# A change to a kernel

A Trainium2 kernel in raw Bass. Each change is traced through the code before it is run; then its result is given, and at the end why.

## The inputs

From the reference program:

~~~python
kernel_name = 'mk_flamingo_gated_d1_seqx_r4_f5d648'
~~~

The reference program's inputs, by name, type and shape:

~~~text
x: float32 [4, 512, 256]
ctx_2048: float32 [4, 512, 512]
g_xattn: float32 [1]
g_ffn: float32 [1]
L0_xattn_w_qkv: float32 [768, 256]
L0_xattn_w_proj: float32 [256, 256]
L0_xattn_b_proj: float32 [256]
L0_ffn_router_w: float32 [256, 8]
L0_ffn_w1: float32 [8, 256, 1024]
L0_ffn_w2: float32 [8, 1024, 256]
L0_ffn_bias: float32 [1, 1, 256]
~~~

## The kernel

This version passes the check below. Parts that the changes do not touch are left out, as marked.

~~~python
from contextlib import ExitStack
import concourse.bass as bass
from concourse import mybir
ALU = mybir.AluOpType
ACT = mybir.ActivationFunctionType
F32 = mybir.dt.float32
F32R = mybir.dt.float32r
BF16 = mybir.dt.bfloat16
U32 = mybir.dt.uint32
I32 = mybir.dt.int32
AX_X = mybir.AxisListType.X
P = 128
B, T, C = 4, 512, 256
H, D = 16, 16
TC = 512
NKEY = TC + T
KT = NKEY // P
QT = T // P
G, HG = 4, 4
NGROUP = B * G
E, F, TOPK = 8, 1024, 2
EW = 32
NTOK = B * T
CAP = NTOK // E
SLOTS = TOPK * CAP
NSLOT = E * SLOTS
ROW = C + TOPK + 1
NPART = 3
PAIRS = [(0, 0), (0, 1), (0, 2), (1, 0), (1, 1), (2, 0)]
KROWS = len(PAIRS) * D
AROWS = KROWS + NPART
EPS = 1e-5
ROOT_SEED = 1597463007.0
NEWTON = 3
NORM_LINKS = 7 + 3 * NEWTON
NOBODY = 1 << 20
DROPPED = 1 << 16
SLOTS_PER_GROUP = 16
STEPS = NGROUP * SLOTS_PER_GROUP
PERIOD = G * SLOTS_PER_GROUP
LEAD = 24
TURN = PERIOD - LEAD
UNITS_AFTER = {B - 2: (2, 2, 2, 2, 2), B - 1: (2, 2, 2, 4, 4)}
NP = 4
# ... lines 45 to 69 left out
ROUTE_AT = {7: ["attn_t0"], 8: ["attn_t1"], 10: ["proj0"], 11: ["stats0"], 12: ["proj1"],
# ... lines 71 to 74 left out
LAST_EARLY = {STEPS - 23: "last_t0", STEPS - 19: "last_proj0", STEPS + 2: "last_proj_2", STEPS + 6: "last_proj_3"}
LAST_ROUTE_AT = {7: ["last_t1"], 8: ["last_proj1", "variance"] + ["newton"] * NEWTON + ["norm0", "norm1"],
                 9: ["last_x1_t"], 10: ["router", "router_t", "softmax", "top2", "expert_of", "ranks", "scatter"]}
SHARED = ("last_t0", "last_t1", "turn_out", "turn_max", "attn_t0", "attn_t1", "proj0", "proj1", "x1_t0", "x1_t1", "router", "router_t",
          "ranks")
TURNS = 2 * G + 9
class Tally:
    def __init__(self):
        self.n, self.reg, self.per = 0, None, 0
    def step(self, m=1):
        self.n += m
    def at(self, d=0):
        return self.n + d if self.reg is None else self.reg * self.per + (self.n + d)
    def begin(self, reg, per):
        self.reg, self.per, self.n0 = reg, per, self.n
    def end(self, turns):
        assert self.n - self.n0 == self.per, (self.n - self.n0, self.per)
        self.n, self.reg = self.n0 + self.per * turns, None
def build(nc, x_in, ctx_kT, ctx_v, g_x, g_f, w_qkvT, w_projT, b_proj, router_w, w1, w2, bias, out):
    stack = ExitStack()
    phase1 = ExitStack()
    phase2 = ExitStack()
    def sb(name, shape, dt, where=stack):
        return where.enter_context(nc.sbuf_tensor(name, shape, dt))
    def sem(name):
        return stack.enter_context(nc.semaphore(name))
    with stack:
# ... lines 102 to 108 left out
        tanh_g = sb("tanh_g", [P, 2], F32)
        b_row = sb("b_row", [P, C], F32)
        bias_row = sb("bias_row", [P, C], F32)
        x_sb = sb("x_sb", [P, B * QT, C], F32)
# ... lines 113 to 115 left out
        meanvar = sb("meanvar", [P, B * QT, 2], F32)
        rstd = sb("rstd", [P, B * QT], F32)
        var = sb("var", [P, B * QT], F32)
        held_p = sb("held_p", [P, 10], F32)
        held = sb("held", [P, 2], F32)
# ... lines 121 to 127 left out
        o_natT = sb("o_natT", [P, 2, T], F32, phase1)
        w_p = sb("w_p", [P, 2, C], F32, phase1)
        w_r = sb("w_r", [P, 2, EW], F32, phase1)
        lgT = sb("logits_T", [P, P], F32, phase1)
        xd = sb("xd", [P, QT, ROW], F32, phase1)
        x1T = sb("x1T", [P, 2, T], F32, phase1)
        rden = sb("rden", [P, QT, HG], F32, phase1)
        mx = sb("mx", [P, 2, SLOTS_PER_GROUP], F32, phase1)
        neg_m = sb("neg_m", [SLOTS_PER_GROUP, P], F32, phase1)
        neg_parts = sb("neg_parts", [SLOTS_PER_GROUP, NPART, P], BF16, phase1)
        lmax = sb("lmax", [P, QT], F32, phase1)
        lshift = sb("lshift", [P, QT, E], F32, phase1)
        lexp = sb("lexp", [P, QT, E], F32, phase1)
# ... lines 141 to 146 left out
        hot_sum = sb("hot_sum", [P, TOPK * E], F32, phase1)
        carry = sb("carry", [P, TOPK * E], BF16, phase1)
        pos = sb("pos", [P, QT, TOPK * E], F32, phase1)
        over = sb("over", [P, QT, TOPK * E], F32, phase1)
        slot_f = sb("slot_f", [P, QT, TOPK], F32, phase1)
        slot_u = sb("slot_u", [P, QT, TOPK], U32, phase1)
        parts = sb("parts", [P, NPART, 4, T], BF16, phase1)
        c_parts = sb("c_parts", [P, NPART, 2, T], BF16, phase1)
        empty = sb("empty", [P, ROW], F32, phase1)
        with ExitStack() as early:
            xn = sb("xn", [P, QT, C], F32, early)
            xnT = sb("xnT", [P, 2, T], F32, early)
            w_qkv = sb("w_qkv", [P, 2, 3 * C], F32, early)
            qk = sb("qk", [P, 4, T], F32, early)
            ctxk = sb("ctxk", [P, 2, T], F32, early)
        pexp = [sb(f"pexp{i}", [P, HG, T], F32, phase1) for i in range(NP)]
        phase1.close()
        w1_p = [[sb(f"w1_{h}0", [P, 2, F], F32R, phase2) for h in ("hi", "lo")]]
        w2_p = [[sb(f"w2_{h}0", [P, F // P, C], F32R, phase2) for h in ("hi", "lo")]]
        w1_raw.append(sb("w1_raw1", [P, 2, F], F32, phase2))
        w2_raw.append(sb("w2_raw1", [P, F // P, C], F32, phase2))
# ... lines 168 to 176 left out
        ps = stack.enter_context(nc.psum_tensor("ps", [P, 8, 512], F32))
        q_dram = nc.dram_tensor("q_parts", (B, NPART, C, T), BF16, kind="Internal").ap()
        k_dram = nc.dram_tensor("k_parts", (B, NPART, C, NKEY), BF16, kind="Internal").ap()
        slot_dram = nc.dram_tensor("slot_rows", (NSLOT, ROW), F32, kind="Internal").ap()
        chain_v, chain_p = sem("chain_v"), sem("chain_p")
# ... lines 182 to 189 left out
        parts_done, cparts_done = [sem("q_parts_done"), sem("k_parts_done")], sem("cparts_done")
        parts_out, cparts_out = [sem("q_parts_stored"), sem("k_parts_stored")], sem("cparts_stored")
        xb_done = sem("xb_done")
# ... lines 193 to 196 left out
        st_ready, exp_done = sem("scores_ready"), sem("exp_done")
        pv_done, o_copied = sem("pv_done"), sem("o_copied")
        v_set = sem("v_set")
        misc_ready, misc_free = sem("misc_ready"), sem("misc_free")
        shift_done = sem("shift_parts_done")
        x1_done, xd_done = sem("x1_done"), sem("xd_done")
        last_ready, x1T_done = sem("last_ready"), sem("x1T_done")
        lexp_done, hot_done, slot_done = sem("lexp_done"), sem("hot_done"), sem("slot_done")
        res_done, res_out, scattered = sem("residual_done"), sem("residual_stored"), sem("scattered")
        w_raw_in = [sem(f"w_raw_in{i}") for i in range(2)]
        xe_in = [sem(f"xe_in{i}") for i in range(2)]
        xeT_ready, xeT_done = sem("xeT_ready"), sem("xeT_done")
        w_hi, w1_lo, w2_lo = sem("w_hi"), sem("w1_lo"), sem("w2_lo")
# ... lines 210 to 212 left out
        xd_free = sem("xd_free")
        def bank(i, n=1):
            return ps[:, i, :] if n == 1 else ps[:, i:i + n, :]
        def pieces(x):
            flat = x[:, :, :].rearrange("p a b -> p (a b)")
            return [flat[:, 0:F], flat[:, F:2 * F]]
        def scores_bank(c, j):
            return bank(j if c > STEPS - LEAD and c % 2 else 4 + j)
        MISC = bank(7)
        SPE = SLOTS // P
        FT = F // P
        def run_steps(eng, steps, tallies, turn=TURN):
            steps(0, turn)
            with eng.Fori(0, B - 1) as i:
                for t, per in tallies:
                    t.begin(i, per)
                steps(turn, turn + PERIOD, i)
                for t, per in tallies:
                    t.end(B - 1)
            steps(turn + PERIOD * (B - 1), STEPS + PERIOD)
# ... lines 233 to 236 left out
            def load_ctxk(b):
                sp.wait_ge(cparts_done, b + 1)
                sp.dma_start(ctxk[:, :, :], ctx_kT[b].rearrange("(m p) t -> p m t", p=P)).then_inc(ctxk_in, 16)
            def store_ctx(b):
                sp.wait_ge(cparts_done, b + 2)
                for i in range(NPART):
                    sp.dma_start(k_dram[b, i, :, 0:TC].rearrange("(m p) t -> p m t", p=P),
                                 c_parts[:, i, :, :]).then_inc(cparts_out, 16)
                if b + 1 < B:
                    load_ctxk(b + 1)
            def store_qk(b):
                for half, dram in enumerate((q_dram[b], k_dram[b, :, :, TC:NKEY])):
                    sp.wait_ge(parts_done[half], b + 2)
                    for i in range(NPART):
                        sp.dma_start(dram[i].rearrange("(m p) t -> p m t", p=P),
                                     parts[:, i, 2 * half:2 * half + 2, :]).then_inc(parts_out[half], 16)
            def wait_stored(b):
                sp.wait_ge(cparts_out, 3 * 16 * (b + 2))
                for half in range(2):
                    sp.wait_ge(parts_out[half], 3 * 16 * (b + 2))
            def fill_slots(piece):
                n = NSLOT // P // 4
                sp.wait_ge(empty_done, 1)
                sp.dma_start(slot_dram.rearrange("(n p) c -> p n c", p=P)[:, piece * n:(piece + 1) * n, :],
                             empty[:, :].rearrange("p (o c) -> p o c", o=1).to_broadcast([P, n, ROW])) \
                    .then_inc(empty_out, 16)
            def shift_rows(g):
                sp.wait_ge(shift_done, shifts.at())
                for i in range(NPART):
                    sp.dma_start(q6[KROWS + i:KROWS + i + 1, HG * g:HG * (g + 1), :]
                                 .rearrange("o h (q t) -> o (h q) t", t=P),
                                 neg_parts[:, i, :]).then_inc(shift_in[g], 16)
            def load_weights(e, k):
                sp.dma_start(w1_raw[k][:, :, :], w1[bass.ds(e, 1)].rearrange("a (k p) f -> p (a k) f", p=P)) \
                    .then_inc(w_raw_in[k], 16)
                sp.dma_start(w2_raw[k][:, :, :], w2[bass.ds(e, 1)].rearrange("a (k p) c -> p (a k) c", p=P)) \
                    .then_inc(w_raw_in[k], 16)
            def load_rows(e, k):
                sp.dma_start(xe[k][:, :, :], slot_dram[bass.ds(e * SLOTS, SLOTS), :]
                             .rearrange("(s p) c -> p s c", p=P)).then_inc(xe_in[k], 16)
            def load_group(b, g):
                for r, (pq, pk) in enumerate(PAIRS):
                    sp.dma_start(q6[r * D:(r + 1) * D, HG * g:HG * (g + 1), :],
                                 q_dram[bass.ds(b, 1), pq, HG * D * g:HG * D * (g + 1), :]
                                 .rearrange("a (h d) t -> d (a h) t", d=D)).then_inc(qk_in[g], 16)
                    sp.dma_start(k6[r * D:(r + 1) * D, HG * g:HG * (g + 1), :],
                                 k_dram[bass.ds(b, 1), pk, HG * D * g:HG * D * (g + 1), :]
                                 .rearrange("a (h d) t -> d (a h) t", d=D)).then_inc(qk_in[g], 16)
# ... lines 285 to 323 left out
            def steps(c0, c1, i=0):
                for c in range(c0, c1):
                    for what, n in steps_at(c):
                        if what == "scores":
                            st.step(2)
                        elif what == "load":
                            sp.wait_ge(st_ready, st.at(-4))
                            load_group(i + n // G, n % G)
                        elif what == "turn_max":
                            shifts.step()
                            shift_rows(n % G)
# ... lines 335 to 341 left out
            def reload(n, k):
                sp.wait_ge(w1_lo, n * 2 + 2)
                sp.wait_ge(w2_lo, n * 2 + 2)
                load_weights(n + 2, k)
                sp.wait_ge(y_done, (n + 1) * SPE + 2)
                load_rows(n + 2, k)
# ... lines 348 to 352 left out
        def _(pool):
            link_n = Tally()
            def link(ins):
                ins.then_inc(chain_p, 1)
                link_n.step()
                pool.wait_ge(chain_p, link_n.at())
            def touch(k):
                return pool.tensor_tensor(held_p[:, k:k + 1], held_p[:, 9:10], held_p[:, 9:10], ALU.mult)
            def hold(k):
                touch(k).then_inc(chain_p, 1)
                link_n.step()
            def copy(dst, src):
                names = {2: "p (a) -> p a", 3: "p (a b) -> p a b", 4: "p (a b c) -> p a b c"}[len(src.shape)]
                units = {k: 1 for k in "abc"[:len(src.shape) - 2]}
                one = held_p[0:src.shape[0], 9:10].rearrange(names, **units)
                return pool.tensor_tensor(dst, src, one.to_broadcast(list(src.shape)), ALU.mult)
            def spread(row, n):
                return row[:, :].rearrange("p (o c) -> p o c", o=1).to_broadcast([P, n, C])
# ... lines 371 to 391 left out
            def batch(b):
                pool.wait_ge(ctxk_in, (b + 1) * 16)
                pool.wait_ge(cparts_out, (b + 1) * (3 * 16))
                link(copy(c_parts[:, 0], ctxk[:, :, :]))
                link(pool.tensor_tensor(ctxk[:, :, :], ctxk[:, :, :], c_parts[:, 0], ALU.subtract))
                link(copy(c_parts[:, 1], ctxk[:, :, :]))
                pool.tensor_tensor(c_parts[:, 2], ctxk[:, :, :], c_parts[:, 1], ALU.subtract) \
                    .then_inc(cparts_done, 1)
            pv, turn, rt = Tally(), Tally(), Tally()
            def set_v(b, g):
                for half in range(2):
                    ins = copy(
                        v_ones[:, half * QT:(half + 1) * QT, HG * g:HG * (g + 1), 0:D],
                        v_stash[:, half, bass.ds(b, 1), :, HG * D * g:HG * D * (g + 1)]
                        .rearrange("p o t (h d) -> p (o t) h d", d=D))
                ins.then_inc(v_set, 1)
            def cut_max():
                pool.wait_ge(misc_free, turn.at())
                link(copy(neg_parts[:, 0, :], neg_m[:, :]))
                link(pool.tensor_tensor(neg_m[:, :], neg_m[:, :], neg_parts[:, 0, :], ALU.subtract))
                link(copy(neg_parts[:, 1, :], neg_m[:, :]))
                pool.tensor_tensor(neg_parts[:, 2, :], neg_m[:, :], neg_parts[:, 1, :], ALU.subtract) \
                    .then_inc(shift_done, 1)
            def last_part(b):
                pool.wait_ge(middle_done, b + 1)
                pool.tensor_tensor(parts[:, 2, 0:2, :], qk[:, 0:2, :], parts[:, 1, 0:2, :], ALU.subtract) \
                    .then_inc(parts_done[0], 1)
# ... lines 419 to 437 left out
            pool.wait_ge(xn_done, B)
            pool.tensor_tensor(x_sb[:, :, :], x_sb[:, :, :], spread(b_row, B * QT), ALU.add).then_inc(xb_done, 1)
            def cut_w1(n, k):
                for j, (lo, raw, hi) in enumerate(zip(pieces(w1_p[k][1]), pieces(w1_raw[k]), pieces(w1_p[k][0]))):
                    pool.wait_ge(w_hi, n * 4 + (j + 1))
                    pool.tensor_tensor(lo, raw, hi, ALU.subtract).then_inc(w1_lo, 1)
            def steps(c0, c1, i=0):
                for c in range(c0, c1):
                    for what, n in steps_at(c):
                        if what in SHARED:
                            turn.step()
                        if what == "norm1" and c >= STEPS:
                            cut_w1(0, 0)
                        if what == "values":
                            pv.step()
                        elif what == "set_v":
                            pool.wait_ge(pv_done, pv.at(-1 - 2 * KT))
                            set_v(i + n // G, n % G)
                        elif what == "turn_max":
                            pool.wait_ge(shift_in[(n - 1) % G], (i + ((n - 1) // G + 1)) * (16 * NPART))
                            cut_max()
                        elif what == "scatter":
                            rt.step()
                            pool.wait_ge(empty_out, 4 * 16)
                            pool.wait_ge(slot_done, rt.at())
                            hold(0)
                            for t in range(QT):
                                for k in range(TOPK):
                                    pool.indirect_dma_start(
                                        out=slot_dram, out_offset=bass.IndirectOffsetOnAxis(
                                            ap=slot_u[:, t, k:k + 1], axis=0),
                                        in_=xd[:, t, :], in_offset=None,
                                        bounds_check=NSLOT - 1, oob_is_err=False).then_inc(scattered, 16)
                            pool.wait_ge(xd_done, rt.at())
                            rows = x_sb[:, bass.ds(i * QT + n * QT, QT), :]
                            pool.tensor_tensor(rows, rows, spread(bias_row, QT), ALU.add).then_inc(res_done, 1)
                            pool.wait_ge(res_done, rt.at())
                            hold(1)
                            pool.dma_start(out[bass.ds(i * T + n * T, T), :].rearrange("(q p) c -> p q c", p=P),
                                           rows).then_inc(res_out, 16)
                            pool.wait_ge(scattered, rt.at() * (QT * TOPK * 16))
                            touch(2).then_inc(xd_free, 1)
            run_steps(pool, steps, [(pv, G * KT), (turn, TURNS), (rt, 1), (link_n, 3 * G + 2)])
            def add_rows(n, k):
                pool.wait_ge(tok_done, n + 1)
                link(touch(8))
                for s in range(SPE):
                    pool.wait_ge(y_done, n * SPE + (s + 3))
                    hold(3 + s)
                    pool.indirect_dma_start(
                        out=out, out_offset=bass.IndirectOffsetOnAxis(ap=tok_u[k][:, s:s + 1], axis=0),
                        in_=y_sb[k][:, s, :], in_offset=None, bounds_check=NTOK - 1, oob_is_err=False,
                        compute_op=ALU.add).then_inc(added, 16)
                pool.wait_ge(added, n * (SPE * 16) + SPE * 16)
                touch(7).then_inc(rows_added, 1)
# ... lines 493 to 503 left out
        @block.scalar
        def _(act):
            act.sem_inc(qkv_out, 6)
            act.sem_inc(h_out, 4)
            act.wait_ge(gate_in, 32)
            act.activation(tanh_g[:, :], gates[:, :], ACT.Tanh).then_inc(gates_done, 1)
            st, kt_n, turn, oc, rt, tmax = (Tally() for _ in range(6))
            def evict(dst, scale=1.0, src=MISC):
                turn.step()
                act.wait_ge(misc_ready, turn.at())
                return act.activation(dst, src, ACT.Copy, scale=scale).then_inc(misc_free, 1)
            def cut_high(n, k):
                act.wait_ge(w_raw_in[k], (n - k) * 16 + 32)
                for raw, part in ((w1_raw, w1_p), (w2_raw, w2_p)):
                    for hi, src in zip(pieces(part[k][0]), pieces(raw[k])):
                        act.activation(hi, src, ACT.Copy).then_inc(w_hi, 1)
            def turn_max():
                tmax.step()
                evict(neg_m[:, :], -1.0, MISC[0:SLOTS_PER_GROUP, 0:P])
            def project(b, last=False):
                for k in range(2):
                    act.wait_ge(xnT_ready, b * 2 + (k + 1))
                    act.activation(xnT[:, k, :], bank(6 + k), ACT.Copy).then_inc(xnT_done, 1)
                for j in range(2):
                    act.wait_ge(qkv_ready, b * 6 + (j + 1))
                    act.activation(v_stash[:, 1, bass.ds(b, 1), 2 * j:2 * j + 2, :].rearrange("p o t c -> p (o t c)"),
                                   bank(6 + j), ACT.Copy).then_inc(qkv_out, 1)
                for m in range(4):
                    if m % 2 == 0:
# ... lines 533 to 536 left out
                    act.activation(qk[:, m, :], bank(4 + m % 2), ACT.Copy, scale=scale)
                    act.activation(parts[:, 0, m, :], bank(4 + m % 2), ACT.Copy, scale=scale).then_inc(qkv_out, 1)
                    if m == 2:
                        act.wait_ge(high_done, b + 1)
                        act.activation(parts[:, 1, 0:2, :], qk[:, 0:2, :], ACT.Copy).then_inc(middle_done, 1)
                        if last:
                            turn_max()
# ... lines 544 to 546 left out
            def steps(c0, c1, i=0):
                for c in range(c0, c1):
                    for what, n in steps_at(c):
                        if what == "scores":
                            kt, pair = c % SLOTS_PER_GROUP // 2, c % 2
                            buf = pexp[kt % NP]
                            if pair == 0:
                                kt_n.step()
                                if c >= 2 * NP:
                                    act.wait_ge(pv_done, kt_n.at(-NP))
                            for j in range(2):
                                st.step()
                                act.wait_ge(st_ready, st.at())
                                act.activation(buf[:, 2 * pair + j, :], scores_bank(c, j), ACT.Exp).then_inc(exp_done, 1)
                        elif what == "copy_out":
                            oc.step()
                            act.wait_ge(pv_done, oc.at() * KT)
                            act.wait_ge(misc_ready, turn.at())
                            act.activation(o_t[:, :], bank(6), ACT.Copy).then_inc(o_copied, 1)
                        elif what == "turn_max":
                            act.wait_ge(shift_done, tmax.at())
                            turn_max()
                        elif what in ("attn_t0", "attn_t1"):
                            evict(o_natT[:, int(what[-1]), :])
                        elif what in ("last_t0", "last_t1"):
                            evict(o_natT[:, int(what[-1]), :])
                        elif what in ("x1_t0", "x1_t1"):
                            evict(x1T[:, int(what[-1]), :])
                        elif what == "router":
                            evict(lgT[:, :], src=MISC[:, 0:P])
                        elif what == "last_x1_t":
                            act.wait_ge(last_ready, 3)
                            act.activation(x1T[:, 0, :], bank(4), ACT.Copy).then_inc(x1T_done, 1)
                        elif what in SHARED:
                            turn.step()
                        elif what == "softmax":
                            rt.step()
                            act.wait_ge(misc_free, turn.at())
                            act.activation(lexp[:, :, :], lshift[:, :, :], ACT.Exp).then_inc(lexp_done, 1)
                        if what == "last_t1":
                            cut_high(0, 0)
            for half in range(2):
                act.wait_ge(parts_done[half], B + 1)
            act.wait_ge(cparts_done, B + 1)
            run_steps(act, steps, [(st, 2 * PERIOD), (kt_n, G * KT), (turn, TURNS), (oc, G), (rt, 1), (tmax, G)])
            def hidden(n):
                for f in range(FT):
                    act.wait_ge(h_ready, n * FT + (f + 1))
                    act.wait_ge(hid_done, n * FT + (f + 1))
                    act.activation(hid[:, f % 4, :], bank(2 + f % 4), ACT.Gelu_apprx_tanh).then_inc(h_out, 1)
                    act.wait_ge(h_out, n * FT + (f + 5))
                    act.activation(hid_p[0][:, f, :], hid[:, f % 4, :], ACT.Copy).then_inc(hhi_done, 1)
            hidden(0)
            with act.Fori(0, (E - 2) // 2) as j:
# ... lines 601 to 607 left out
        def _(dve):
            link_n = Tally()
            def link(ins):
                ins.then_inc(chain_v, 1)
                link_n.step()
                dve.wait_ge(chain_v, link_n.at())
            def hold():
                dve.tensor_copy(held[:, 0:1], held[:, 1:2]).then_inc(chain_v, 1)
                link_n.step()
            def x_row(b, t):
                return x_sb[:, bass.ds(b * QT + t, 1), :].rearrange("p o c -> p (o c)")
            def moments(slots, row):
                for t in slots:
                    ins = dve.bn_stats(stats[:, t, :], row(t))
                return ins
            def variance(slots):
                hold()
                for t in slots:
                    ins = dve.bn_aggr(meanvar[:, t, :], stats[:, t, :])
                link(ins)
                at = slice(slots[0], slots[-1] + 1)
                link(dve.tensor_scalar(var[:, at], meanvar[:, at, 1], EPS, None, ALU.add))
                link(dve.tensor_scalar(rstd[:, at].bitcast(I32), var[:, at].bitcast(I32), -0.5, ROOT_SEED,
                                       ALU.mult, ALU.add))
            def newton(slots):
                at = slice(slots[0], slots[-1] + 1)
                link(dve.scalar_tensor_tensor(out=root_t[:, at], in0=rstd[:, at], scalar=-0.5, in1=rstd[:, at],
                                              op0=ALU.mult, op1=ALU.mult))
                link(dve.tensor_tensor(root_t[:, at], root_t[:, at], var[:, at], ALU.mult))
                link(dve.scalar_tensor_tensor(out=rstd[:, at], in0=root_t[:, at], scalar=1.5, in1=rstd[:, at],
                                              op0=ALU.add, op1=ALU.mult))
            def normalise(dst, b, tiles, slot=0):
                for t in tiles:
                    ins = dve.tensor_scalar(dst[:, t, 0:C], x_row(b, t), meanvar[:, slot + t, 0:1],
                                            rstd[:, slot + t:slot + t + 1], ALU.subtract, ALU.mult)
                return ins
            def norms_of(slots):
                link(moments(slots, lambda t: x_sb[:, t, :]))
                variance(slots)
                for _ in range(NEWTON):
                    newton(slots)
            def cut_q(b):
                dve.wait_ge(qkv_out, b * 6 + 10)
                dve.tensor_tensor(qk[:, 0:2, :], qk[:, 0:2, :], parts[:, 0, 0:2, :], ALU.subtract) \
                    .then_inc(high_done, 1)
            def cut_k(b):
                dve.wait_ge(qkv_out, b * 6 + 12)
                x = qk[:, 2:4, :]
                link(dve.tensor_tensor(x, x, parts[:, 0, 2:4, :], ALU.subtract))
                link(dve.tensor_copy(parts[:, 1, 2:4, :], x))
                dve.tensor_tensor(parts[:, 2, 2:4, :], x, parts[:, 1, 2:4, :], ALU.subtract) \
                    .then_inc(parts_done[1], 1)
            unit, turn, rt = Tally(), Tally(), Tally()
            def row_max(u):
                unit.step()
                dve.wait_ge(s_ready, unit.at())
                group, j = u // SLOTS_PER_GROUP, u % SLOTS_PER_GROUP
                dve.reduce_max(mx[:, group % 2, j:j + 1], bank(2 * (u % 2), 2).rearrange("p a t -> p (a t)"),
                               AX_X).then_inc(max_done, 1)
            def normalise_next(b):
                for t in range(QT):
                    slot = b * QT + t
                    ins = dve.tensor_scalar(xn[:, t, :], x_row(b, t), at_slot(meanvar[:, :, 0], slot),
                                            at_slot(rstd, slot), ALU.subtract, ALU.mult)
                ins.then_inc(xn_done, 1)
            def at_slot(x, slot):
                return x[:, bass.ds(slot, 1)]
            def next_batch(b):
                dve.wait_ge(xnT_ready, (b + 1) * 2)
                normalise_next(b + 1)
# ... lines 678 to 705 left out
            def wait_turn():
                turn.step()
                dve.wait_ge(misc_ready, turn.at())
            def per_row(x, n, shape):
                return x.rearrange("p (q o) -> p q o", o=1).to_broadcast(shape)
            def steps(c0, c1, i=0):
                for c in range(c0, c1):
                    for what, n in steps_at(c):
                        if what == "max":
                            row_max(n)
                        elif what == "turn_out":
# ... lines 717 to 719 left out
                            g = n % G
                            dve.tensor_tensor(
                                o_nat[:, :, HG * D * g:HG * D * (g + 1)].rearrange("p q (h d) -> p q h d", d=D),
                                o4[:, :, :, 0:D],
                                rden[:, :, :].rearrange("p q (h o) -> p q h o", o=1).to_broadcast([P, QT, HG, D]),
                                ALU.mult).then_inc(misc_free, 1)
                        elif what in ("proj0", "proj1"):
                            wait_turn()
                            j = int(what[-1])
                            rows = x_sb[:, bass.ds((i + n) * QT + 2 * j, 2), :].rearrange("p o c -> p (o c)")
                            dve.wait_ge(xb_done, 1)
                            dve.scalar_tensor_tensor(out=rows, in0=MISC, scalar=tanh_g[:, 0:1], in1=rows,
                                                     op0=ALU.mult, op1=ALU.add).then_inc(misc_free, 1)
                        elif what == "last_proj1":
                            for j in range(2):
                                rows = x_sb[:, n * QT + 2 * j:n * QT + 2 * j + 2, :]
                                dve.wait_ge(last_ready, j + 1)
                                link(dve.scalar_tensor_tensor(out=rows, in0=bank(2 - 2 * j, 2)[:, :, 0:C], scalar=tanh_g[:, 0:1], in1=rows,
                                                              op0=ALU.mult, op1=ALU.add))
# ... lines 739 to 741 left out
                        elif what == "last_x1_t":
                            dve.wait_ge(last_ready, 4)
                            dve.tensor_copy(x1T[:, 1, :], bank(5)).then_inc(x1T_done, 1)
                            cut_w2(0, 0, 0)
                            cut_w2(0, 0, 1)
                        elif what in ("stats0", "stats1"):
                            dve.wait_ge(misc_free, turn.at())
                            hold()
                            half = int(what[-1])
                            ins = moments(range(2 * half, 2 * half + 2), lambda t: x_row(i + n, t))
                            if half:
                                link(ins)
                        elif what == "variance":
                            variance(range(QT))
                        elif what == "newton":
                            newton(range(QT))
                        elif what == "norm0":
                            rt.step()
                            dve.wait_ge(xd_free, rt.at())
                            normalise(xd, i + n, (0, 1))
                        elif what == "norm1":
                            normalise(xd, i + n, (2, 3)).then_inc(x1_done, 1)
                        elif what == "router_t":
                            wait_turn()
                            lg = MISC[:, 0:P].rearrange("p (q e) -> p q e", e=EW)[:, :, 0:E]
                            link(dve.tensor_reduce(lmax[:, :], lg, AX_X, ALU.max))
                            dve.tensor_tensor(lshift[:, :, :], lg, per_row(lmax[:, :], E, [P, QT, E]),
                                              ALU.subtract).then_inc(misc_free, 1)
                        elif what == "top2":
                            dve.wait_ge(lexp_done, rt.at())
                            link(dve.tensor_reduce(lsum[:, :], lexp[:, :, :], AX_X, ALU.add))
                            link(dve.reciprocal(lsum[:, :], lsum[:, :]))
# ... lines 774 to 794 left out
                        elif what == "ranks":
# ... lines 796 to 800 left out
                            dve.tensor_scalar(over[:, :, :], rk, float(CAP), float(DROPPED), ALU.is_ge, ALU.mult) \
                                .then_inc(misc_free, 1)
                            link(dve.tensor_reduce(hot_sum[:, :], hot[:, :, :].rearrange("p q n -> p n q"),
                                                   AX_X, ALU.add))
                            dve.wait_ge(misc_free, turn.at())
                            dve.tensor_tensor(carry[:, :], carry[:, :], hot_sum[:, :], ALU.add)
                            link(dve.tensor_tensor(pos[:, :, :], pos[:, :, :], over[:, :, :], ALU.add))
# ... lines 808 to 812 left out
                            turn.step()
            def cut_w2(n, k, j):
                dve.wait_ge(w_hi, n * 4 + (j + 3))
                dve.tensor_tensor(pieces(w2_p[k][1])[j], pieces(w2_raw[k])[j], pieces(w2_p[k][0])[j],
                                  ALU.subtract).then_inc(w2_lo, 1)
            turn.step()
            run_steps(dve, steps, [(unit, PERIOD), (turn, TURNS), (rt, 1),
                                   (link_n, G + NORM_LINKS + 1 + 8 + 4)])
            def cut_rows(n, k):
                for c in range(2):
                    dve.wait_ge(xeT_ready, n * 2 + (c + 1))
                    link(dve.tensor_copy(xeT[0][:, c, :], bank(c)))
                    dve.tensor_tensor(xeT[1][:, c, :], bank(c), xeT[0][:, c, :], ALU.subtract).then_inc(xeT_done, 1)
                dve.wait_ge(rows_added, n + 1)
                dve.tensor_copy(tok_u[k][:, :], xe[k][:, :, ROW - 1]).then_inc(tok_done, 1)
            def results(n, k):
                for s in range(SPE):
                    dve.wait_ge(y_ready, n * SPE + (s + 1))
                    w = C + s * P // CAP
                    dve.tensor_scalar(y_sb[k][:, s, :], bank(6 + s % 2)[:, 0:C], xe[k][:, s, w:w + 1], None,
                                      ALU.mult).then_inc(y_done, 1)
            def hidden(n, k, first=False):
                for f in range(FT):
                    dve.wait_ge(hhi_done, n * FT + (f + 1))
                    dve.tensor_tensor(hid_p[1][:, f, :], hid[:, f % 4, :], hid_p[0][:, f, :], ALU.subtract) \
                        .then_inc(hid_done, 1)
                    if f in (1, 3) and not first:
                        cut_w2(n, k, f // 2)
            cut_rows(0, 0)
            hidden(0, 0, first=True)
            def expert(n, k):
                cut_rows(n, k)
                results(n - 1, 1 - k)
                hidden(n, k)
# ... lines 847 to 854 left out
        def _(pe):
# ... lines 856 to 858 left out
            def max_scores(u, i=0):
                g, j = u // SLOTS_PER_GROUP, u % SLOTS_PER_GROUP
                head, qt = g % G * HG + j // QT, j % QT
                if j == 0:
                    pe.wait_ge(qk_in[g % G], (i + (g // G + 1)) * (2 * 16 * len(PAIRS)))
                if u >= 2:
                    pe.wait_ge(max_done, unit.at(-1))
                for half in range(2):
                    mm = pe.matmul(bank(2 * (u % 2) + half), q6[0:KROWS, head, qt * P:(qt + 1) * P],
                                   k6[0:KROWS, head, half * 512:(half + 1) * 512], start=True, stop=True)
                mm.then_inc(s_ready, 1)
                unit.step()
            def take_turn(u=None):
                if u is None:
                    pe.wait_ge(misc_free, turn.at())
                turn.step()
            def turn_max(g, first=False):
                pe.wait_ge(max_done, group_units(g))
                take_turn(0 if first else None)
                pe.transpose(MISC[0:SLOTS_PER_GROUP, 0:P], mx[:, g % 2, :], ident[:, :]).then_inc(misc_ready, 1)
            tm = Tally()
            def group_units(g):
                tm.step()
                return tm.at() * SLOTS_PER_GROUP
            def project(b, counts=()):
                def units(point):
                    if counts:
                        for _ in range(counts[point]):
                            max_scores(unit.n)
# ... lines 888 to 917 left out
            def steps(c0, c1, i=0):
                for c in range(c0, c1):
                    s = c % SLOTS_PER_GROUP
                    for what, n in steps_at(c):
# ... lines 922 to 990 left out
                        elif what in ("last_proj0", "last_proj_2", "last_proj_3", "last_proj1"):
                            if what in ("last_proj0", "last_proj1"):
                                pe.wait_ge(misc_free, turn.at())
                                pe.wait_ge(consts_in, 4 * 16)
                            else:
                                pe.wait_ge(exp_done, 2 * STEPS)
                            half = int(what == "last_proj1")
                            tiles = {"last_proj0": (0, 1), "last_proj1": range(QT)}.get(what, (int(what[-1]),))
                            for t in tiles:
                                mm = pe.matmul(bank((2 + t) % QT)[:, 0:C], o_natT[:, half, t * P:(t + 1) * P],
                                               w_p[:, half, :], start=(half == 0), stop=(half == 1))
                                if half and t % 2:
                                    mm.then_inc(last_ready, 1)
                        elif what == "last_x1_t":
                            pe.wait_ge(x1_done, rt.at())
                            for k in range(2):
                                for q in range(QT):
                                    mm = pe.transpose(bank(4 + k)[:, q * P:(q + 1) * P], xd[:, q, k * P:(k + 1) * P],
                                                      ident[:, :])
                                mm.then_inc(last_ready, 1)
                        elif what == "router":
# ... lines 1012 to 1019 left out
                        elif what == "router_t":
                            take_turn()
                            pe.transpose(MISC[:, 0:P], lgT[:, :], ident[:, :]).then_inc(misc_ready, 1)
                        elif what == "ranks":
                            take_turn()
# ... lines 1025 to 1033 left out
            def to_out(c):
                return -1 if c < STEPS else 0
            run_steps(pe, steps, [(unit, PERIOD), (st, 2 * PERIOD), (pv, G * KT), (turn, TURNS), (group, G),
                                  (rt, 1), (tm, G)])
            def rows(n, k):
                pe.wait_ge(xe_in[k], (n - k) * 8 + 16)
                for c in range(2):
                    for s in range(SPE):
                        mm = pe.transpose(bank(c)[:, s * P:(s + 1) * P], xe[k][:, s, c * P:(c + 1) * P], ident[:, :])
                    mm.then_inc(xeT_ready, 1)
            PASSES = [(0, 0), (0, 1), (1, 0)]
            def hidden(n, k):
                pe.wait_ge(w1_lo, n * 2 + 2)
                for f in range(FT):
                    pe.wait_ge(h_out, n * FT + (f + 1))
                    terms = [(c, a, b) for c in range(2) for a, b in PASSES]
                    for c, a, b in terms:
                        if f == 0 and (a, b) == PASSES[0]:
                            pe.wait_ge(xeT_done, n * 2 + (c + 1))
                        mm = pe.matmul(bank(2 + f % 4), w1_p[k][a][:, c, f * P:(f + 1) * P], xeT[b][:, c, :],
                                       start=(c, a, b) == terms[0], stop=(c, a, b) == terms[-1])
                    mm.then_inc(h_ready, 1)
            def results(n, k):
                pe.wait_ge(w2_lo, n * 2 + 2)
                for s in range(SPE):
                    pe.wait_ge(y_done, n * SPE + (s + 1))
                    terms = [(f, a, b) for f in range(FT) for a, b in PASSES]
                    for f, a, b in terms:
                        if s == 0 and (a, b) == PASSES[0]:
                            pe.wait_ge(hid_done, n * FT + (f + 5))
                        mm = pe.matmul(bank(6 + s % 2)[:, 0:C], hid_p[a][:, f, s * P:(s + 1) * P], w2_p[k][b][:, f, :],
                                       start=(f, a, b) == terms[0], stop=(f, a, b) == terms[-1])
                    mm.then_inc(y_ready, 1)
# ... lines 1067 to 1079 left out
_OUT = ((B, T, C), "float32")
def kernel(**inputs):
# ... lines 1082 to 1102 left out
    args = [nc.dram_tensor(k, v.shape, mybir.dt.from_np(v.dtype), kind="ExternalInput").ap()
            for k, v in arrays.items()]
    args.append(nc.dram_tensor("out", (NTOK, C), F32, kind="ExternalOutput").ap())
# ... lines 1106 to 1109 left out
~~~

## The check

Each version is built for the chip and then run in the instruction-level simulator with its race detector on. The run must end, and the outputs must be finite and agree with the reference within bounds. A version can fail by a data race, a semaphore race, a deadlock, NaN or inf, wrong values, a read of memory that it has not written, or a refusal by the build. The simulator fills memory that was never written with NaN and refuses most reads of bytes that still belong to an earlier tile.

## Change 1, to the kernel above

~~~diff
--- before.py
+++ after.py
@@ -131,6 +131,7 @@
         lgT = sb("logits_T", [P, P], F32, phase1)
         xd = sb("xd", [P, QT, ROW], F32, phase1)
         x1T = sb("x1T", [P, 2, T], F32, phase1)
+        shift = sb("shift", [P, QT], F32, phase1)
         rden = sb("rden", [P, QT, HG], F32, phase1)
         mx = sb("mx", [P, 2, SLOTS_PER_GROUP], F32, phase1)
         neg_m = sb("neg_m", [SLOTS_PER_GROUP, P], F32, phase1)
@@ -150,6 +151,8 @@
         over = sb("over", [P, QT, TOPK * E], F32, phase1)
         slot_f = sb("slot_f", [P, QT, TOPK], F32, phase1)
         slot_u = sb("slot_u", [P, QT, TOPK], U32, phase1)
+        with ExitStack() as early:
+            prj = sb("prj", [P, 2, T], F32, early)
         parts = sb("parts", [P, NPART, 4, T], BF16, phase1)
         c_parts = sb("c_parts", [P, NPART, 2, T], BF16, phase1)
         empty = sb("empty", [P, ROW], F32, phase1)
@@ -157,8 +160,10 @@
             xn = sb("xn", [P, QT, C], F32, early)
             xnT = sb("xnT", [P, 2, T], F32, early)
             w_qkv = sb("w_qkv", [P, 2, 3 * C], F32, early)
+            sb("to_third", [P, HG * T - 6 * C], F32, early)
+            ctxk = sb("ctxk", [P, 2, T], F32, early)
+            sb("to_fourth", [P, 2, T], F32, early)
             qk = sb("qk", [P, 4, T], F32, early)
-            ctxk = sb("ctxk", [P, 2, T], F32, early)
         pexp = [sb(f"pexp{i}", [P, HG, T], F32, phase1) for i in range(NP)]
         phase1.close()
         w1_p = [[sb(f"w1_{h}0", [P, 2, F], F32R, phase2) for h in ("hi", "lo")]]
@@ -200,6 +205,7 @@
         misc_ready, misc_free = sem("misc_ready"), sem("misc_free")
         shift_done = sem("shift_parts_done")
         x1_done, xd_done = sem("x1_done"), sem("xd_done")
+        root_done, x1_added = sem("root_done"), sem("x1_added")
         last_ready, x1T_done = sem("last_ready"), sem("x1T_done")
         lexp_done, hot_done, slot_done = sem("lexp_done"), sem("hot_done"), sem("slot_done")
         res_done, res_out, scattered = sem("residual_done"), sem("residual_stored"), sem("scattered")
@@ -448,6 +454,12 @@
                             turn.step()
                         if what == "norm1" and c >= STEPS:
                             cut_w1(0, 0)
+                        if what in ("proj0", "proj1"):
+                            half = int(what[-1])
+                            rows = x_sb[:, bass.ds((i + n) * QT + 2 * half, 2), :].rearrange("p o c -> p (o c)")
+                            pool.wait_ge(xb_done, 1)
+                            pool.wait_ge(misc_free, turn.at())
+                            pool.tensor_tensor(rows, rows, prj[:, half, :], ALU.add).then_inc(x1_added, 1)
                         if what == "values":
                             pv.step()
                         elif what == "set_v":
@@ -507,11 +519,11 @@
             act.sem_inc(h_out, 4)
             act.wait_ge(gate_in, 32)
             act.activation(tanh_g[:, :], gates[:, :], ACT.Tanh).then_inc(gates_done, 1)
-            st, kt_n, turn, oc, rt, tmax = (Tally() for _ in range(6))
+            st, kt_n, turn, oc, rt, tmax, nt = (Tally() for _ in range(7))
             def evict(dst, scale=1.0, src=MISC):
                 turn.step()
                 act.wait_ge(misc_ready, turn.at())
-                return act.activation(dst, src, ACT.Copy, scale=scale).then_inc(misc_free, 1)
+                return act.activation(dst, src, ACT.Identity, scale=scale).then_inc(misc_free, 1)
             def cut_high(n, k):
                 act.wait_ge(w_raw_in[k], (n - k) * 16 + 32)
                 for raw, part in ((w1_raw, w1_p), (w2_raw, w2_p)):
@@ -552,6 +564,11 @@
                             buf = pexp[kt % NP]
                             if pair == 0:
                                 kt_n.step()
+                                if c == 4:
+                                    act.wait_ge(cparts_done, B + 1)
+                                if c == 6:
+                                    act.wait_ge(parts_done[0], B + 1)
+                                    act.wait_ge(parts_done[1], B + 1)
                                 if c >= 2 * NP:
                                     act.wait_ge(pv_done, kt_n.at(-NP))
                             for j in range(2):
@@ -572,6 +589,21 @@
                             evict(o_natT[:, int(what[-1]), :])
                         elif what in ("x1_t0", "x1_t1"):
                             evict(x1T[:, int(what[-1]), :])
+                        elif what in ("proj0", "proj1"):
+                            evict(prj[:, int(what[-1]), :], scale=tanh_g[:, 0:1])
+                        elif what in ("norm0", "norm1"):
+                            if what == "norm0":
+                                nt.step()
+                                act.wait_ge(root_done, nt.at())
+                                act.wait_ge(xd_free, nt.at())
+                            if what == "norm0" or c < STEPS:
+                                for t in ((0, 1) if what == "norm0" else (2, 3)):
+                                    ins = act.activation(
+                                        xd[:, t, 0:C],
+                                        x_sb[:, bass.ds((i + n) * QT + t, 1), :].rearrange("p o c -> p (o c)"),
+                                        ACT.Identity, bias=shift[:, t:t + 1], scale=rstd[:, t:t + 1])
+                                if what == "norm1" or c >= STEPS:
+                                    ins.then_inc(x1_done, 1)
                         elif what == "router":
                             evict(lgT[:, :], src=MISC[:, 0:P])
                         elif what == "last_x1_t":
@@ -585,10 +617,8 @@
                             act.activation(lexp[:, :, :], lshift[:, :, :], ACT.Exp).then_inc(lexp_done, 1)
                         if what == "last_t1":
                             cut_high(0, 0)
-            for half in range(2):
-                act.wait_ge(parts_done[half], B + 1)
-            act.wait_ge(cparts_done, B + 1)
-            run_steps(act, steps, [(st, 2 * PERIOD), (kt_n, G * KT), (turn, TURNS), (oc, G), (rt, 1), (tmax, G)])
+            run_steps(act, steps, [(st, 2 * PERIOD), (kt_n, G * KT), (turn, TURNS), (oc, G), (rt, 1), (tmax, G),
+                                   (nt, 1)])
             def hidden(n):
                 for f in range(FT):
                     act.wait_ge(h_ready, n * FT + (f + 1))
@@ -657,7 +687,7 @@
                 link(dve.tensor_copy(parts[:, 1, 2:4, :], x))
                 dve.tensor_tensor(parts[:, 2, 2:4, :], x, parts[:, 1, 2:4, :], ALU.subtract) \
                     .then_inc(parts_done[1], 1)
-            unit, turn, rt = Tally(), Tally(), Tally()
+            unit, turn, rt, xa = (Tally() for _ in range(4))
             def row_max(u):
                 unit.step()
                 dve.wait_ge(s_ready, unit.at())
@@ -723,13 +753,6 @@
                                 o4[:, :, :, 0:D],
                                 rden[:, :, :].rearrange("p q (h o) -> p q h o", o=1).to_broadcast([P, QT, HG, D]),
                                 ALU.mult).then_inc(misc_free, 1)
-                        elif what in ("proj0", "proj1"):
-                            wait_turn()
-                            j = int(what[-1])
-                            rows = x_sb[:, bass.ds((i + n) * QT + 2 * j, 2), :].rearrange("p o c -> p (o c)")
-                            dve.wait_ge(xb_done, 1)
-                            dve.scalar_tensor_tensor(out=rows, in0=MISC, scalar=tanh_g[:, 0:1], in1=rows,
-                                                     op0=ALU.mult, op1=ALU.add).then_inc(misc_free, 1)
                         elif what == "last_proj1":
                             for j in range(2):
                                 rows = x_sb[:, n * QT + 2 * j:n * QT + 2 * j + 2, :]
@@ -745,7 +768,8 @@
                             cut_w2(0, 0, 0)
                             cut_w2(0, 0, 1)
                         elif what in ("stats0", "stats1"):
-                            dve.wait_ge(misc_free, turn.at())
+                            xa.step()
+                            dve.wait_ge(x1_added, xa.at())
                             hold()
                             half = int(what[-1])
                             ins = moments(range(2 * half, 2 * half + 2), lambda t: x_row(i + n, t))
@@ -757,10 +781,13 @@
                             newton(range(QT))
                         elif what == "norm0":
                             rt.step()
+                            dve.scalar_tensor_tensor(out=shift[:, :], in0=meanvar[:, 0:QT, 0], scalar=-1.0,
+                                                     in1=rstd[:, 0:QT], op0=ALU.mult, op1=ALU.mult) \
+                                .then_inc(root_done, 1)
+                        elif what == "norm1" and c >= STEPS:
                             dve.wait_ge(xd_free, rt.at())
-                            normalise(xd, i + n, (0, 1))
-                        elif what == "norm1":
-                            normalise(xd, i + n, (2, 3)).then_inc(x1_done, 1)
+                            hold()
+                            normalise(xd, n, (2, 3)).then_inc(x1_done, 1)
                         elif what == "router_t":
                             wait_turn()
                             lg = MISC[:, 0:P].rearrange("p (q e) -> p q e", e=EW)[:, :, 0:E]
@@ -816,7 +843,7 @@
                 dve.tensor_tensor(pieces(w2_p[k][1])[j], pieces(w2_raw[k])[j], pieces(w2_p[k][0])[j],
                                   ALU.subtract).then_inc(w2_lo, 1)
             turn.step()
-            run_steps(dve, steps, [(unit, PERIOD), (turn, TURNS), (rt, 1),
+            run_steps(dve, steps, [(unit, PERIOD), (turn, TURNS), (rt, 1), (xa, 2),
                                    (link_n, G + NORM_LINKS + 1 + 8 + 4)])
             def cut_rows(n, k):
                 for c in range(2):
@@ -1002,7 +1029,7 @@
                                 if half and t % 2:
                                     mm.then_inc(last_ready, 1)
                         elif what == "last_x1_t":
-                            pe.wait_ge(x1_done, rt.at())
+                            pe.wait_ge(x1_done, rt.at(1))
                             for k in range(2):
                                 for q in range(QT):
                                     mm = pe.transpose(bank(4 + k)[:, q * P:(q + 1) * P], xd[:, q, k * P:(k + 1) * P],
~~~

### Trace

1. Hunks in order.
 - `shift` [P, QT] F32, 16 bytes a partition, is added to phase1 after `x1T`.
 - `prj` [P, 2, T] F32 is placed in a stack that closes before `parts`.
 - `ctxk` and `qk` change places, with two fillers.
 - Semaphores `root_done` and `x1_added` are added.
 - Pool adds `prj` into `x_sb` at proj0/proj1.
 - ACT gets tally `nt`, and `evict` uses Identity.
 - ACT waits on `cparts_done` and `parts_done` at c == 4 and c == 6 instead of before `run_steps`.
 - ACT evicts proj0/proj1 from MISC (bank 7) and does the normalisation into `xd`.
 - DVE loses proj0/proj1, gets tally `xa`, writes `shift`, and normalises only tiles 2 and 3 of the last batch.
 - PE waits on `x1_done` for `rt.at(1)`.

2. Early layout. pexp buffers are 4*512*4 = 8192 bytes. Offsets from the start: `xn` 0–4096, `xnT` 4096–8192, `w_qkv` 8192–14336, `to_third` (2048−1536)*4 = 2048 bytes to 16384, `ctxk` 16384–20480, `to_fourth` to 24576, `qk` 24576–32768. Thus pexp0 covers xn and xnT, pexp1 w_qkv, pexp2 ctxk, pexp3 qk. The end, 32768, equals that of the four pexp buffers, so the peak does not grow here.

3. Do the later waits still protect those bytes? c = 0, 1 write pexp0 and c = 2, 3 write pexp1. Their old contents are read by PE, and each exp follows `act.wait_ge(st_ready, st.at())` from a later matmul; the Trainium skill's TensorE page has matmuls complete in program order. c = 4 writes pexp2 after `cparts_done` reaches B + 1 = 5, whose last increment is on Pool's final read of ctxk. c = 6 writes pexp3 after both `parts_done` reach 5: Pool's `last_part` and DVE's `cut_k` are the last readers of qk, and `cut_q` and the ACT cut precede `middle_done`. c == 4 and 6 occur only in `steps(0, turn)`, with turn = 40. Closed.

4. `prj` is 4096 bytes, and `parts[:, 0]` is 4*512*2 = 4096 bytes: exact alias. Could ACT write prj while SP still stores parts of the last batch? `wait_stored` asks for `parts_out` 48*(b + 2), the loads of q6/k6 feed PE, and PE feeds `st_ready` and `misc_ready`. The call of `wait_stored` is in left-out lines; the loads show the last batch's parts stored if it is made for the last batch before them. Engine readers of parts end before `parts_done` 5, waited at c == 6. The routing of batch 0 is later. Closed if so.

5. MISC turns. SHARED holds proj0 and proj1, so Pool's `turn.step()` runs first and `pool.wait_ge(misc_free, turn.at())` counts the turn of this projection, as `cut_max` does. ACT's `evict` steps its tally once, replacing the generic `elif what in SHARED` step. On DVE a `turn.step()` remains at the end of the chain; its condition is left out, but TURNS = 4+4+2+2+2+1+1+1 = 17 requires such a branch for attn_t0 and the like, and proj0 now falls there. misc_free is still incremented once per turn, by ACT in DVE's place.

6. Pool's add: x_sb and prj are SBUF, shapes [P, 512] on both sides. Its own earlier `x_sb += b_row` is covered by `pool.wait_ge(xb_done, 1)`. The ACT write of prj is covered by misc_free. Is the next overwrite of prj ordered after this read? x1_added goes to DVE stats, then root_done, then ACT: yes.

7. `xa`: stats0 of batch 0 waits 1, stats1 waits 2; batch 1 waits 3 and 4; batch 2 waits 5 and 6. Pool produces two per batch in proj0, proj1 order. The last batch uses `last_proj1` on DVE and has no stats item. The per-loop count (xa, 2) matches. PSUM is no longer read there, so dropping the misc_free wait leaves nothing exposed.

8. `shift`: in0 is meanvar[:, 0:4, 0] and in1 rstd[:, 0:4], both [P, 4], after the link that ends `newton`. It computes −mean*rstd. ACT waits `root_done` nt = 1, 2, 3, 4, then computes x*rstd + shift, which is (x − mean)*rstd apart from fp32 rounding. The skill's ScalarE page gives `func(scale * in + bias)` with per-partition pointers, so both operands are legal; Identity is in the budget list as exact to 1 ULP.

9. Can ACT read x_sb before Pool's add? DVE waited x1_added for both halves before root_done. For the last batch DVE writes x_sb through `link`. Is shift or rstd overwritten for the next batch while ACT reads? ACT's norm1 gives x1_done, PE transposes from xd, and DVE's router_t waits misc_ready before the next variance. The x1_t wait in PE is left out, but its increments are unchanged at one per batch. Closed on that chain.

10. `xd`: ACT waits `xd_free` nt.at(), the value DVE used. DVE's later writes into xd and slot_u follow `lexp_done`, after ACT's wait. Scatter follows slot_done, which follows router work and so the transposes of ACT's tiles. Pool's bias add on x_sb follows xd_done on the same chain.

11. Last batch. c >= STEPS: ACT norm0 writes tiles 0 and 1 and increments x1_done; norm1 is skipped on ACT. DVE waits xd_free, calls `hold()` and writes tiles 2 and 3, incrementing once. Total 3 + 2 = 5. PE waits `rt.at(1)`, 4 + 1 = 5, so neither increment alone meets it. The two engines write disjoint tiles. `hold` adds one to link_n outside the loop, with its own increment, so later links agree and the in-loop constant stands.

12. New reader of tanh_g on ACT: ACT wrote it itself with `gates_done`. The skill's Bass page lists same-engine waits as often required. The wait on gates_done is left out; DVE used tanh_g in the same steps before and still does in last_proj1, and the DVE–PE misc chain (turn_out precedes proj) leads back to ACT through misc_ready. The position of that wait cannot be read.

13. Deadlock: each new wait is on an item that stands earlier, or the same item on another engine, in the shared `steps_at` order. norm0 on ACT needs DVE's norm0, which needs Pool's proj items. Pool's proj needs ACT's proj. All point backwards; no cycle is seen.

14. Phase2 overlays: everything after `shift` moves up slightly while phase2 starts at the same place. The first 32 KiB of phase2 (w1_p, w2_p) is written late in routing; the phase1 tensors it covers stand mostly in left-out lines, before shift. Space growth is 16 bytes plus any padding. Two more semaphores are few, though the total is not printed.

15. No fault follows from the printed lines. The riskiest access is ACT's write to `prj` over parts, closed if the stored parts precede the q6 loads; next is the split x1_done count, closed by `rt.at(1)`. Rounding near a routing tie and the unseen gates_done wait leave some doubt. The forecast is a pass.

Verdict before the run: it passes the check (chance of passing: 82 in 100).

### Result

The version failed with a data race.

~~~text
RaceCondition: Single-core race (core 0)
WRITE(held) without proper synchronization with prior op WRITE(held) which is DVE instruction #201, but this WRITE is only synchronized with DVE instructions through #200.
Prior Instruction I-2982 : DVE TensorCopy wait:S[x1_added]>=R[DVE_tmp_2979] out=[dt.float32@held_set:[[2, 128], [1, 1]]] in=[dt.float32@held_set+1:[[2, 128], [1, 1]]]  update:S[chain_v]++1
Current Instruction I-3012 : DVE TensorCopy wait:S[x1_added]>=R[DVE_tmp_3009] out=[dt.float32@held_set:[[2, 128], [1, 1]]] in=[dt.float32@held_set+1:[[2, 128], [1, 1]]]  update:S[chain_v]++1
~~~

## Why change 1 failed

Another version passed the same check. Against the failing version:

~~~diff
--- before.py
+++ after.py
@@ -32,7 +32,7 @@
 EPS = 1e-5
 ROOT_SEED = 1597463007.0
 NEWTON = 3
-NORM_LINKS = 7 + 3 * NEWTON
+NORM_LINKS = 8 + 3 * NEWTON
 NOBODY = 1 << 20
 DROPPED = 1 << 16
 SLOTS_PER_GROUP = 16
@@ -459,6 +459,7 @@
                             rows = x_sb[:, bass.ds((i + n) * QT + 2 * half, 2), :].rearrange("p o c -> p (o c)")
                             pool.wait_ge(xb_done, 1)
                             pool.wait_ge(misc_free, turn.at())
+                            hold(3 + half)
                             pool.tensor_tensor(rows, rows, prj[:, half, :], ALU.add).then_inc(x1_added, 1)
                         if what == "values":
                             pv.step()
@@ -481,6 +482,7 @@
                                         in_=xd[:, t, :], in_offset=None,
                                         bounds_check=NSLOT - 1, oob_is_err=False).then_inc(scattered, 16)
                             pool.wait_ge(xd_done, rt.at())
+                            hold(5)
                             rows = x_sb[:, bass.ds(i * QT + n * QT, QT), :]
                             pool.tensor_tensor(rows, rows, spread(bias_row, QT), ALU.add).then_inc(res_done, 1)
                             pool.wait_ge(res_done, rt.at())
@@ -489,7 +491,7 @@
                                            rows).then_inc(res_out, 16)
                             pool.wait_ge(scattered, rt.at() * (QT * TOPK * 16))
                             touch(2).then_inc(xd_free, 1)
-            run_steps(pool, steps, [(pv, G * KT), (turn, TURNS), (rt, 1), (link_n, 3 * G + 2)])
+            run_steps(pool, steps, [(pv, G * KT), (turn, TURNS), (rt, 1), (link_n, 3 * G + 5)])
             def add_rows(n, k):
                 pool.wait_ge(tok_done, n + 1)
                 link(touch(8))
@@ -772,9 +774,7 @@
                             dve.wait_ge(x1_added, xa.at())
                             hold()
                             half = int(what[-1])
-                            ins = moments(range(2 * half, 2 * half + 2), lambda t: x_row(i + n, t))
-                            if half:
-                                link(ins)
+                            link(moments(range(2 * half, 2 * half + 2), lambda t: x_row(i + n, t)))
                         elif what == "variance":
                             variance(range(QT))
                         elif what == "newton":
~~~

The message names the pair: two DVE TensorCopy writes of `held`, each waiting on `x1_added`. Only the stats0/stats1 branch of `hold()` follows such a wait, so I-2982 is likely the stats0 hold and I-3012 the stats1 hold of one batch. stats0 runs `hold()` then `moments`, but `if half: link(ins)` links only stats1. Nothing on DVE therefore waits for the first hold to complete.

Before the change, DVE ran proj1 between the two, with `.then_inc(misc_free, 1)`, and stats1 waited `dve.wait_ge(misc_free, turn.at())`. That count included DVE's own proj1, issued after the first hold, and so carried the order. The change gives that increment to ACT and waits on Pool's `x1_added`; DVE is then synchronized only through #200, while the hold is #201.

The repair puts `link(...)` around `moments` in both halves: its `chain_v` count includes the hold, so stats1 starts after it. The constant in `NORM_LINKS` goes from 7 to 8, so its value from 16 to 17, for the extra link per trip. The Pool holds in the same diff write `held_p`, not `held`, and do not order this pair. This creates a real order.

The rule is the message's: a rewrite by DVE of what DVE itself wrote needs synchronisation. On a chip this pair is harmless by the code: both copy `held[:, 1:2]` into `held[:, 0:1]`, and no printed line reads that column. The Trainium skill also calls VectorE's queue strict FIFO. Not run on a chip.

The trace in hindsight. Step 7 went wrong. It counted `x1_added` correctly, then closed with "dropping the misc_free wait leaves nothing exposed". It asked only whether PSUM was still read, and not what else that wait ordered. The removed proj branch was a DVE instruction whose own `misc_free` increment lay between two writes of `held`; removing it together with the wait took away DVE's wait on its own earlier work.

`hold()` is printed: it writes `held[:, 0:1]`, increments `chain_v` and does not wait. The stats branch shows `hold()` in both halves and `link(ins)` only `if half`. Those lines sufficed to see two writes of the same bytes with no completed link between them.

Step 11 looked at `hold` but only at its effect on `link_n`, never at the bytes it writes. Step 15 then ranked `prj` as the riskiest access and inherited the gap. The other printed counts, such as TURNS = 17 and 4096 bytes for `prj`, hold on recount.

To carry over. When a change moves an instruction to another engine and replaces a wait that counted its increment, check what that self-wait ordered on the old engine, scratch writes such as `held` included.
